# A change to a kernel

A Trainium2 kernel in Tile. Each change is traced through the code before it is run; then its result is given, and at the end why.

## The inputs

From the reference program:

~~~python
kernel_name = 'mk_adj_preln_d4_adj_128_70de87'
~~~

The reference program's inputs, by name, type and shape:

~~~text
x: float32 [64, 256, 128]
adj: float32 [64, 256, 256]
L0_gnn_Wq: float32 [128, 128]
L0_gnn_bq: float32 [128]
L0_gnn_Wk: float32 [128, 128]
L0_gnn_bk: float32 [128]
L0_gnn_Wv: float32 [128, 128]
L0_gnn_bv: float32 [128]
L0_gnn_Wo: float32 [128, 128]
L0_gnn_bo: float32 [128]
L1_gnn_W_pre: float32 [128, 128]
L1_gnn_a_snd: float32 [128]
L1_gnn_a_rec: float32 [128]
L2_gnn_W0: float32 [128, 128]
L2_gnn_a_src0: float32 [4, 32]
L2_gnn_a_dst0: float32 [4, 32]
L2_gnn_W1: float32 [128, 128]
L2_gnn_a_src1: float32 [4, 32]
L2_gnn_a_dst1: float32 [4, 32]
L3_gnn_W1: float32 [256, 128]
L3_gnn_b1: float32 [128]
L3_gnn_g1: float32 [128]
L3_gnn_be1: float32 [128]
L3_gnn_W2: float32 [256, 128]
L3_gnn_b2: float32 [128]
L3_gnn_g2: float32 [128]
L3_gnn_be2: float32 [128]
~~~

## The kernel

This version passes the check below. Parts that the changes do not touch are left out, as marked.

~~~python
from contextlib import ExitStack
import concourse.bass as bass
import concourse.tile as tile
from concourse import mybir
# ... lines 5 to 10 stand in the diff
P = 128
D = 128
N = 256
# ... lines 14 to 28 stand in the diff
    W0, a_src0, a_dst0, W1, a_src1, a_dst1,
    L3W1, L3b1, L3g1, L3be1, L3W2, L3b2, L3g2, L3be2,
    out,
):
    nc = tc.nc
    V, S, G, T = nc.vector, nc.scalar, nc.gpsimd, nc.tensor
    NBATCH = x.shape[0]
    const = ctx.enter_context(tc.tile_pool(name="const", bufs=1))
    big = ctx.enter_context(tc.tile_pool(name="big", bufs=2))
    work = ctx.enter_context(tc.tile_pool(name="work", bufs=1))
    small = ctx.enter_context(tc.tile_pool(name="small", bufs=2))
    edge = ctx.enter_context(tc.tile_pool(name="edge", bufs=2))
    dram = ctx.enter_context(tc.tile_pool(name="dram", bufs=1, space=bass.MemoryType.DRAM))
    psum_w = ctx.enter_context(tc.tile_pool(name="psum_w", bufs=2, space=bass.MemoryType.PSUM))
    psum = ctx.enter_context(tc.tile_pool(name="psum", bufs=3, space=bass.MemoryType.PSUM))
    psum_a = ctx.enter_context(tc.tile_pool(name="psum_a", bufs=1, space=bass.MemoryType.PSUM))
    def ct(shape, name):
        return const.tile(shape, F32, tag=name, name=name)
    def pt():
        return psum.tile([P, 512], F32, tag="pt", name="pt")
    def load(src, name):
        t = ct(list(src.shape), name)
        nc.sync.dma_start(t, src)
        return t
    def load_row(src, name):
        t = ct([P, D], name)
        nc.sync.dma_start(t, src[None, :].to_broadcast([P, D]))
        return t
    def load_col(src, name):
        t = ct([P, 1], name)
        nc.sync.dma_start(t, src[:, None])
        return t
    ident = ct([P, P], "ident")
    make_identity(nc, ident)
    ones = ct([P, N], "ones")
    V.memset(ones, 1.0)
    m_half = ct([P, NB], "m_half")
    V.memset(m_half, -0.5)
    eps_c = ct([P, 1], "eps")
    V.memset(eps_c, EPS)
    def load_t(src, name):
        raw = work.tile([P, P], F32, tag="wraw", name="wraw", bufs=2)
        nc.sync.dma_start(raw, src)
        p = pt()
        T.transpose(p[:, :P], raw, ident)
        t = ct([P, P], name)
        V.tensor_copy(t, p[:, :P])
        return t
    wq_t, wk_t, wv_t, wo_t = load_t(Wq, "wq"), load_t(Wk, "wk"), load_t(Wv, "wv"), load_t(Wo, "wo")
    bq_c, bk_c = load_col(bq, "bq"), load_col(bk, "bk")
    bv_r, bo_r = load_row(bv, "bv"), load_row(bo, "bo")
    wpre = load(W_pre, "wpre")
    arec = load_col(a_rec, "arec")
    asnd_c = load_col(a_snd, "asnd_c")
    asnd = ct([P, P], "asnd")
    V.tensor_copy(asnd, asnd_c.to_broadcast([P, P]))
    head_rows = ct([P, HEADS], "head_rows")
    V.memset(head_rows, 1.0)
    G.affine_select(out=head_rows, in_=head_rows, compare_op=ALU.is_ge, fill=0.0,
                    base=0, pattern=[[-HD, HEADS]], channel_multiplier=1)
    G.affine_select(out=head_rows, in_=head_rows, compare_op=ALU.is_ge, fill=0.0,
                    base=HD - 1, pattern=[[HD, HEADS]], channel_multiplier=-1)
    eye = ct([P, NB, N], "eye")
    V.memset(eye, 0.0)
    for nb in range(NB):
        V.tensor_copy(eye[:, nb, nb * P:(nb + 1) * P], ident)
    neg_eye = ct([P, NB, N], "neg_eye")
    V.tensor_scalar(neg_eye, eye, -1.0, None, op0=ALU.mult)
    low_eye = ct([P, NB, N], "low_eye")
# ... lines 98 to 104 left out
    def gat_weights(W, a_src, a_dst, n):
        dst = load_heads(a_dst, f"dst{n}")
        dst_b = ct([P, K, P], f"dstb{n}")
        V.tensor_copy(dst_b, dst[:, :, None].to_broadcast([P, K, P]))
        return load(W, f"w{n}"), load_heads(a_src, f"src{n}"), dst_b
    gat0 = gat_weights(W0, a_src0, a_dst0, 0)
    gat1 = gat_weights(W1, a_src1, a_dst1, 1)
    w1a, w1b = load(L3W1[0:D, :], "w1a"), load(L3W1[D:2 * D, :], "w1b")
    w2a, w2b = load(L3W2[0:D, :], "w2a"), load(L3W2[D:2 * D, :], "w2b")
    b1_r, g1_r, be1_r = load_row(L3b1, "b1"), load_row(L3g1, "g1"), load_row(L3be1, "be1")
    b2_r, g2_r, be2_r = load_row(L3b2, "b2"), load_row(L3g2, "g2"), load_row(L3be2, "be2")
    def rows(r):
        return r[:, None, :].to_broadcast([P, NB, D])
    def stats(t):
        st = small.tile([P, NB, 6], F32, tag="st", name="st")
        mv = small.tile([P, NB, 2], F32, tag="mv", name="mv", bufs=4)
        for nb in range(NB):
            V.bn_stats(st[:, nb, :], t[:, nb, :])
            V.bn_aggr(mv[:, nb, :], st[:, nb, :])
        return mv
    def normalised(t, o):
        mv = stats(t)
        yield
        rs = small.tile([P, NB], F32, tag="rs", name="rs")
        V.tensor_scalar(rs, mv[:, :, 1], EPS, None, op0=ALU.add)
        G.tensor_tensor(rs, rs, m_half, op=ALU.pow)
        yield
        yield
        for nb in range(NB):
            V.tensor_scalar(o[:, nb, :], t[:, nb, :], mv[:, nb, 0:1], rs[:, nb:nb + 1],
                            op0=ALU.subtract, op1=ALU.mult)
        yield
    def transposed(t, o, func=AF.Copy):
        p = pt()
        for nb in range(NB):
            T.transpose(p[:, nb * P:(nb + 1) * P], t[:, nb, :], ident)
        yield
        S.activation(o, p[:, :N], func)
        yield
    def ln_relu_t(t, o=None):
        xn = work.tile([P, NB, D], F32, tag="xn", name="xn")
        yield from normalised(t, xn)
        if o is None:
            o = work.tile([P, N], F32, tag="hT", name="hT")
        yield from transposed(xn, o, AF.Relu)
        return o
    def mm(o, lhsT, rhs, start=True, stop=True):
        T.matmul(o, lhsT=lhsT, rhs=rhs, start=start, stop=stop)
    def tokens(hT, w):
        p = pt().rearrange("p (a d) -> p a d", a=4)[:, :NB, :]
        for nb in range(NB):
            mm(p[:, nb, :], hT[:, nb * P:(nb + 1) * P], w)
        return p
    def shifted_exp(e):
        mx = small.tile([P, 8], F32, tag="mx", name="mx")
        V.tensor_reduce(mx, e, axis=AX.X, op=ALU.max)
# ... lines 161 to 167 left out
        for mb in range(NB):
# ... lines 169 to 177 left out
        pc = pt()[:, :8 * width].rearrange("p (h d) -> p h d", h=8)
# ... lines 179 to 185 left out
        qT = work.tile([P, N], F32, tag="qT", name="qT")
        kT = work.tile([P, N], F32, tag="kT", name="kT")
# ... lines 188 to 190 left out
        pv = tokens(hT, wv_t)
        mask = work.tile([P, NB, N], F32, tag="mask", name="mask")
# ... lines 193 to 196 left out
        va = work.tile([P, NB, HEADS, HD + 1], F32, tag="va", name="va")
        V.memset(va[:, :, :, HD:HD + 1], 1.0)
        for nb in range(NB):
# ... lines 200 to 206 left out
        cx = work.tile([P, NB, D], F32, tag="cx", name="cx")
        for nb in range(NB):
            e = big.tile([P, 8, N], F32, tag="e", name="e")
            for h in range(0, HEADS, 4):
                ps = psum_w.tile([P, 4, N], F32, tag="ps", name="ps")
# ... lines 212 to 229 left out
        cT = work.tile([P, N], F32, tag="cT", name="cT")
        yield from transposed(cx, cT)
        po = tokens(cT, wo_t)
        V.tensor_tensor(xt, xt, rows(bo_r), op=ALU.add)
        yield
        V.tensor_tensor(xt, xt, po, op=ALU.add)
# ... lines 236 to 241 left out
        V.tensor_tensor(mk, adT, neg_eye, op=ALU.is_gt)
        off = work.tile([P, NB, N], F32, tag="mask", name="off")
        V.tensor_scalar(off, mk, 1.0, BIG, op0=ALU.subtract, op1=ALU.mult)
# ... lines 245 to 249 left out
        for nb in range(NB):
# ... lines 251 to 254 left out
        lo = work.tile([P, NB, N], F32, tag="lo", name="lo")
        for nb in range(NB):
            V.tensor_scalar(lo[:, nb, :], pe[:, :N], er[:, nb:nb + 1], None, op0=ALU.add)
        yield
        V.scalar_tensor_tensor(lo, lo, SLOPE, lo, op0=ALU.mult, op1=ALU.max)
        V.tensor_tensor(lo, lo, off, op=ALU.add)
        yield
        mx = small.tile([P, NB], F32, tag="mx1", name="mx1")
        z = small.tile([P, NB], F32, tag="z1", name="z1")
        V.tensor_reduce(mx, lo, axis=AX.X, op=ALU.max)
# ... lines 265 to 269 left out
        V.tensor_reduce(z, lo, axis=AX.X, op=ALU.add)
        V.reciprocal(z, z)
        V.tensor_tensor(lo, lo, mk, op=ALU.mult)
        gs = work.tile([P, NB, D], F32, tag="gs", name="gs")
        V.tensor_tensor(gs, ph, z[:, :, None].to_broadcast([P, NB, D]), op=ALU.mult)
        yield
        po = pt().rearrange("p (a d) -> p a d", a=4)[:, :NB, :]
        for sb in range(NB):
# ... lines 278 to 280 left out
        V.tensor_tensor(xt, xt, po, op=ALU.add)
        yield
    def gat(hT, off, weights):
        W, src, dst_b = weights
# ... lines 285 to 290 left out
        wa = work.tile([P, NB, K, KD + 1], F32, tag="wa", name="wa")
        V.memset(wa[:, :, :, KD:KD + 1], 1.0)
        for nb in range(NB):
# ... lines 294 to 296 left out
        for nb in range(NB):
# ... lines 298 to 301 left out
        ps = psum_w.tile([P, K, N], F32, tag="ps", name="pst")
# ... lines 303 to 306 left out
        for nb in range(NB):
# ... lines 308 to 310 left out
        V.scalar_tensor_tensor(e, e, SLOPE, e, op0=ALU.mult, op1=ALU.max)
        yield
        for nb in range(NB):
# ... lines 314 to 318 left out
        pc = yield from weighted_sums(eT, lambda h, jb: wa[:, jb, h % K, :], KD + 1)
# ... lines 320 to 324 left out
        ex = work.tile([P, NB, D], F32, tag="ex", name="ex")
        V.tensor_scalar(ex, o, 0.0, None, op0=ALU.min)
# ... lines 327 to 329 left out
        V.tensor_scalar(ex, ex, 1.0, None, op0=ALU.subtract)
        V.scalar_tensor_tensor(o, o, 0.0, ex, op0=ALU.max, op1=ALU.add)
        yield
        return o
    def pair(shape, name, pool=const):
        return [pool.tile(shape, F32, tag=f"{name}{u}", name=f"{name}{u}") for u in range(2)]
    xin, ad_, x3, adT_ = (pair([P, NB, D], "xin"), pair([P, NB, N], "ad"),
                          pair([P, NB, D], "x3"), pair([P, NB, N], "adT"))
    hT3_, aj_, rs_ = pair([P, N], "hT3"), pair([P, NB, D], "aj"), pair([P, NB, N], "rsij")
# ... lines 339 to 346 left out
        xt, ad, adT, hT3, aj, rs = x3[u], ad_[u], adT_[u], hT3_[u], aj_[u], rs_[u]
        G.tensor_copy(xt, xin[u])
        p = pt()
        for nb in range(NB):
# ... lines 351 to 353 left out
        hT = yield from ln_relu_t(xt)
        yield from mha(hT, ad, xt)
        hT = yield from ln_relu_t(xt)
        yield from attention(hT, adT, xt)
        off = work.tile([P, NB, N], F32, tag="mask", name="off2")
        V.tensor_tensor(off, ad, low_eye, op=ALU.is_gt)
        V.tensor_scalar(off, off, 1.0, BIG, op0=ALU.subtract, op1=ALU.mult)
        hT = yield from ln_relu_t(xt)
        g1 = yield from gat(hT, off, gat0)
        g1T = work.tile([P, N], F32, tag="cT", name="g1T")
        yield from transposed(g1, g1T)
        g2 = yield from gat(g1T, off, gat1)
        V.tensor_tensor(xt, xt, g2, op=ALU.add)
        yield from ln_relu_t(xt, hT3)
        cen = []
        for w, bias in ((w1a, None), (w1b, b1_r)):
# ... lines 370 to 381 left out
        cj, ci = cen
        bi = work.tile([P, NB, D], F32, tag="bi", name="bi")
        V.tensor_tensor(bi, ci, rows(g1_r), op=ALU.mult)
        nc.sync.dma_start(rows_d[u].rearrange("(a p) d -> p a d", p=P), bi)
        V.tensor_tensor(aj, cj, rows(g1_r), op=ALU.mult)
        cjT = work.tile([P, N], F32, tag="cjT", name="cjT")
        ciT = work.tile([P, N], F32, tag="ciT", name="ciT")
        yield from transposed(cj, cjT)
        yield from transposed(ci, ciT)
        sj = work.tile([P, N], F32, tag="sj", name="sj")
        si = work.tile([P, N], F32, tag="si", name="si")
        S.activation(sj, cjT, AF.Square)
        S.activation(si, ciT, AF.Square)
        V.tensor_scalar(ciT, ciT, 2.0, None, op0=ALU.mult)
        yield
        pg = pt().rearrange("p (a n) -> p a n", a=NB)
        for jb in range(NB):
# ... lines 399 to 403 left out
        vr = work.tile([P, NB, N], F32, tag="lo", name="vr")
# ... lines 405 to 410 left out
    def edges(b, u):
# ... lines 412 to 422 left out
        def reduce(n):
# ... lines 424 to 428 left out
            for jb in range(NB):
                mm(agg[g * SG:(g + 1) * SG, n // P, :], dg[:, jb, r * SG:(r + 1) * SG],
                   msgs[n // IC][jb][:, n % IC, :],
                   start=r == 0 and jb == 0, stop=r == SG - 1 and jb == NB - 1)
        start(0)
        yield
        for c in range(N // IC + 1):
            if c + 1 < N // IC:
                start(c + 1)
            for i in range(0, NB * IC, 4):
                if c < N // IC:
                    jb, i0 = divmod(i, IC)
                    ms = msgs[c][jb]
                    for k in range(i0, i0 + 4):
                        n = c * IC + k
                        V.scalar_tensor_tensor(ms[:, k, :], ms[:, k, :], rs[:, jb, n:n + 1], be1_r,
                                               op0=ALU.mult, op1=ALU.add)
                    if i0 + 4 == IC:
                        S.activation(ms, ms, AF.Gelu)
                if c > 0:
                    for k in range(i // 2, i // 2 + 2):
                        reduce((c - 1) * IC + k)
                yield
        ag = work.tile([P, NB, D], F32, tag="ag", name="ag")
        S.activation(ag, agg, AF.Copy)
        yield
        aT = work.tile([P, N], F32, tag="aT", name="aT")
        yield from transposed(ag, aT)
        pu = pt().rearrange("p (a d) -> p a d", a=4)[:, :NB, :]
        for nb in range(NB):
            ns = slice(nb * P, (nb + 1) * P)
            mm(pu[:, nb, :], hT3[:, ns], w2a, stop=False)
            mm(pu[:, nb, :], aT[:, ns], w2b, start=False)
        yield
        uu = work.tile([P, NB, D], F32, tag="uu", name="uu")
        V.tensor_tensor(uu, pu, rows(b2_r), op=ALU.add)
        un = work.tile([P, NB, D], F32, tag="un", name="un")
        yield from normalised(uu, un)
        V.tensor_tensor(un, un, rows(g2_r), op=ALU.mult)
        V.tensor_tensor(un, un, rows(be2_r), op=ALU.add)
        V.tensor_tensor(un, un, xt, op=ALU.add)
        nc.sync.dma_start(out[b].rearrange("(a p) d -> p a d", p=P), un)
    def run(steps):
        n = 0
        for _ in steps:
            n += 1
        return n
    def together(first, n_first, second, n_second):
        done = 0
        for i in range(n_first):
            next(first, None)
            while done * n_first < (i + 1) * n_second:
                next(second, None)
                done += 1
        run(first)
        run(second)
    assert NBATCH % 2 == 0 and NBATCH >= 4
    n_edges = (N // IC + 1) * NB * IC // 4
    load_batch(0, 0)
    load_batch(1, 1)
    n_nodes = run(nodes(0))
    with tc.For_i(0, NBATCH - 2, 2) as i:
        for u in range(2):
            load_batch(i + (u + 2), u)
# ... lines 493 to 498 stand in the diff
        'L3_gnn_W1', 'L3_gnn_b1', 'L3_gnn_g1', 'L3_gnn_be1', 'L3_gnn_W2', 'L3_gnn_b2', 'L3_gnn_g2',
        'L3_gnn_be2']
def kernel(**inputs):
    import numpy as _np
    import concourse.bacc as _bacc
    import concourse.tile as _tile
    from concourse import mybir as _mybir
    from concourse.bass_utils import run_bass_kernel_spmd as _run
    nc = _bacc.Bacc("TRN2", target_bir_lowering=False, num_devices=1)
    arrays, args = {}, []
    for name in _INS:
        a = _np.ascontiguousarray(inputs[name])
        arrays[f"in_{name}_dram"] = a
        args.append(nc.dram_tensor(f"in_{name}_dram", a.shape, _mybir.dt.from_np(a.dtype), kind="ExternalInput").ap())
    shape = tuple(inputs["x"].shape)
    args.append(nc.dram_tensor("out_0_dram", shape, _mybir.dt.float32, kind="ExternalOutput").ap())
    with _tile.TileContext(nc) as tc:
        gnn_stack_kernel(tc, *args)
    r = _run(nc, [arrays], core_ids=[0])
    return r.results[0]["out_0_dram"]
~~~

## The check

Each version is built for the chip and then run in the instruction-level simulator with its race detector on. The run must end, and the outputs must be finite and agree with the reference within bounds. A version can fail by a data race, a semaphore race, a deadlock, NaN or inf, wrong values, a read of memory that it has not written, or a refusal by the build. The simulator fills memory that was never written with NaN and refuses most reads of bytes that still belong to an earlier tile. Tile gives a tile its slot at its first write; tiles of one tag take their slots in the order in which the code first writes them, while other ready work may be reordered; a deadlock over slots is found when the kernel is built.

## Change 1, to the kernel above

~~~diff
--- before.py
+++ after.py
@@ -5,6 +5,9 @@
 from concourse.masks import make_identity
 from concourse._compat import with_exitstack
 F32 = mybir.dt.float32
+BF16 = mybir.dt.bfloat16
+F16 = mybir.dt.float16
+I32 = mybir.dt.int32
 AF = mybir.ActivationFunctionType
 ALU = mybir.AluOpType
 AX = mybir.AxisListType
@@ -14,15 +17,711 @@
 NB = N // P
 HEADS = 8
 HD = D // HEADS
+RG, HG = 4, HEADS // 4
+IC, SG = 16, 32
 K = 4
 KD = D // K
-IC = 16
-SG = 32
+SLOTS, MAXES = 36, 40
+CS = 4
+CHUNKS = SLOTS // CS
+LAG = 1
 EPS = 1e-5
 SLOPE = 0.2
 BIG = 1e30
 @with_exitstack
-def gnn_stack_kernel(
+def listed_pairs(
+    ctx: ExitStack,
+    tc: tile.TileContext,
+    x, adj, Wq, bq, Wk, bk, Wv, bv, Wo, bo, W_pre, a_snd, a_rec,
+    W0, a_src0, a_dst0, W1, a_src1, a_dst1,
+    L3W1, L3b1, L3g1, L3be1, L3W2, L3b2, L3g2, L3be2,
+    out, flag,
+):
+    nc = tc.nc
+    V, S, G, T = nc.vector, nc.scalar, nc.gpsimd, nc.tensor
+    NBATCH = x.shape[0]
+    const = ctx.enter_context(tc.tile_pool(name="const", bufs=1))
+    big = ctx.enter_context(tc.tile_pool(name="big", bufs=2))
+    work = ctx.enter_context(tc.tile_pool(name="work", bufs=1))
+    small = ctx.enter_context(tc.tile_pool(name="small", bufs=2))
+    edge = ctx.enter_context(tc.tile_pool(name="edge", bufs=2))
+    dram = ctx.enter_context(tc.tile_pool(name="dram", bufs=1, space=bass.MemoryType.DRAM))
+    psum_u = ctx.enter_context(tc.tile_pool(name="psum_u", bufs=2, space=bass.MemoryType.PSUM))
+    psum = ctx.enter_context(tc.tile_pool(name="psum", bufs=3, space=bass.MemoryType.PSUM))
+    psum_a = ctx.enter_context(tc.tile_pool(name="psum_a", bufs=1, space=bass.MemoryType.PSUM))
+    def ct(shape, name):
+        return const.tile(shape, F32, tag=name, name=name)
+    def pt():
+        return psum.tile([P, 512], F32, tag="pt", name="pt")
+    def load(src, name):
+        t = ct(list(src.shape), name)
+        nc.sync.dma_start(t, src)
+        return t
+    def load_row(src, name):
+        t = ct([P, D], name)
+        nc.sync.dma_start(t, src[None, :].to_broadcast([P, D]))
+        return t
+    def load_col(src, name):
+        t = ct([P, 1], name)
+        nc.sync.dma_start(t, src[:, None])
+        return t
+    ident = ct([P, P], "ident")
+    make_identity(nc, ident)
+    ident_b = const.tile([P, P], BF16, tag="ident_b", name="ident_b")
+    V.tensor_copy(ident_b, ident)
+    ident_n = const.tile([P, P], BF16, tag="ident_n", name="ident_n")
+    V.tensor_scalar(ident_n, ident, -BIG, None, op0=ALU.mult)
+    ones = ct([P, N], "ones")
+    V.memset(ones, 1.0)
+    m_half = ct([P, NB], "m_half")
+    V.memset(m_half, -0.5)
+    eps_c = ct([P, 1], "eps")
+    V.memset(eps_c, EPS)
+    def load_t(src, name):
+        raw = work.tile([P, P], F32, tag="wraw", name="wraw", bufs=2)
+        nc.sync.dma_start(raw, src)
+        p = pt()
+        T.transpose(p[:, :P], raw, ident)
+        t = ct([P, P], name) if name else work.tile([P, P], F32, tag="wraw_t", name="wraw_t", bufs=1)
+        V.tensor_copy(t, p[:, :P])
+        return t
+    def by_heads(src, bias, first, name):
+        p = load_t(src, None)
+        t = ct([P, HG, RG * 32], name)
+        V.memset(t, 0.0)
+        V.tensor_copy(t.rearrange("p a (r c) -> p (a r) c", c=32)[:, :, 1:1 + HD],
+                      p.rearrange("p (h d) -> p h d", d=HD))
+        c = ct([P, HG], name + "_b")
+        V.memset(c, 0.0)
+        for h in range(HEADS):
+            a, r = divmod(h, RG)
+            V.memset(c[32 * r:32 * r + 1, a:a + 1], first)
+            nc.sync.dma_start(c[32 * r + 1:32 * r + 1 + HD, a:a + 1], bias[h * HD:(h + 1) * HD][:, None])
+        return t, c
+    wq_p, bq_p = by_heads(Wq, bq, 0.0, "wq")
+    wk_p, bk_p = by_heads(Wk, bk, -1.0, "wk")
+    wv_t, wo_t = load_t(Wv, "wv"), load_t(Wo, "wo")
+    va = ct([P, NB, HEADS, 32], "va")
+    V.memset(va, 0.0)
+    V.memset(va[:, :, :, 0:1], 1.0)
+    tiny = ct([P, 32], "tiny")
+    V.memset(tiny, 0.0)
+    V.memset(tiny[:, 0:1], 1e-8)
+    mx_p = ct([P, NB, HG, RG, 32], "mx_p")
+    V.memset(mx_p, 0.0)
+    bv_r, bo_r = load_row(bv, "bv"), load_row(bo, "bo")
+    wpre, wsnd = ct([P, D + 1], "wpre"), ct([P, P], "wsnd")
+    nc.sync.dma_start(wpre[:, :D], W_pre)
+    wpre_t = load_t(W_pre, None)
+    a_c = work.tile([P, 2], F32, tag="a_c", name="a_c")
+    nc.sync.dma_start(a_c[:, 0:1], a_snd[:, None])
+    nc.sync.dma_start(a_c[:, 1:2], a_rec[:, None])
+    wa_p = pt()
+    T.matmul(wa_p[:, :2], lhsT=wpre_t, rhs=a_c, start=True, stop=True)
+    V.tensor_copy(wsnd, wa_p[:, 0:1].to_broadcast([P, P]))
+    V.tensor_copy(wpre[:, D:], wa_p[:, 1:2])
+    eye = work.tile([P, NB, N], F32, tag="off321", name="eye")
+    V.memset(eye, 0.0)
+    for nb in range(NB):
+        V.tensor_copy(eye[:, nb, nb * P:(nb + 1) * P], ident)
+    neg_eye, low_eye = ct([P, NB, N], "neg_eye"), ct([P, NB, N], "low_eye")
+    V.tensor_scalar(neg_eye, eye, -1.0, None, op0=ALU.mult)
+    V.tensor_scalar(low_eye, eye, -3e38, None, op0=ALU.mult)
+    lane = ct([P, 6], "lane")
+    sub1, sub2, snd, rcv, rcv1, rcv5 = (lane[:, c:c + 1] for c in range(6))
+    lane_t = work.tile([6, P], F32, tag="lane_t", name="lane_t")
+    lane_v = work.tile([1, 6, P], F32, tag="off321", name="lane_v")
+    V.memset(lane_v, 0.0)
+    for k in range(K):
+        at = lambda c, o, n: lane_v[:, c, 32 * k + o:32 * k + o + n]
+        V.memset(at(0, 1, 2), -1.0)
+        V.memset(at(0, 4, 2), -1.0)
+        V.memset(at(1, 2, 1), -1.0)
+        V.memset(at(1, 5, 1), -1.0)
+        V.memset(at(2, 0, 3), 1.0)
+        for c in (3, 4, 5):
+            V.memset(at(c, 3, 3), 1.0)
+        V.memset(at(4, 6, 2), -1.0)
+        V.memset(at(5, 6, 2), -5.0)
+    nc.sync.dma_start(lane_t, lane_v.rearrange("o c p -> o (c p)"))
+    lane_p = pt()
+    T.transpose(lane_p[:, :6], lane_t, ident[:6, :6])
+    V.tensor_copy(lane, lane_p[:, :6])
+    mrows = {}
+    for st in "12":
+        mrows[st] = const.tile([P, NB, P], BF16, tag="mrows" + st, name="mrows" + st)
+        V.memset(mrows[st], 0.0)
+    def gat_weights(W, a_src, a_dst, n):
+        st = work.tile([P, P], F32, tag="wraw", name="st", bufs=2)
+        V.memset(st, 0.0)
+        for k in range(K):
+            for c, a in ((0, a_dst), (3, a_src)):
+                for s in range(3):
+                    nc.sync.dma_start(st[k * KD:(k + 1) * KD, 32 * k + c + s:32 * k + c + s + 1], a[k, :][:, None])
+        w_t = load_t(W, None)
+        p = pt()
+        T.matmul(p[:, :P], lhsT=w_t, rhs=st, start=True, stop=True)
+        r = ct([P, P], f"wr{n}")
+        V.tensor_copy(r, p[:, :P])
+        return load(W, f"w{n}"), r
+    gat0 = gat_weights(W0, a_src0, a_dst0, 0)
+    gat1 = gat_weights(W1, a_src1, a_dst1, 1)
+    w2a, w2b = load(L3W2[0:D, :], "w2a"), load(L3W2[D:2 * D, :], "w2b")
+    b1_r, g2_r, be2_r = load_row(L3b1, "b1"), load_row(L3g2, "g2"), load_row(L3be2, "be2")
+    g1_c, be1_c, b2_c = load_col(L3g1, "g1"), load_col(L3be1, "be1"), load_col(L3b2, "b2")
+    def centred(t, o):
+        s = small.tile([P, 1], F32, tag="wsum", name="wsum")
+        V.tensor_reduce(s, t, axis=AX.X, op=ALU.add)
+        V.tensor_scalar(s, s, 1.0 / D, None, op0=ALU.mult)
+        V.tensor_scalar(o, t, s, None, op0=ALU.subtract)
+    w1c, w1s = [], []
+    for h in range(2):
+        w1 = work.tile([P, D], F32, tag="wraw", name="w1raw", bufs=2)
+        nc.sync.dma_start(w1, L3W1[h * D:(h + 1) * D, :])
+        w1c.append(ct([P, D], f"w1c{h}"))
+        centred(w1, w1c[h])
+    centred(b1_r, b1_r)
+    bound, bsq = ct([P, D], "bound"), work.tile([P, D], F32, tag="wraw", name="bsq", bufs=2)
+    for h in range(2):
+        sq = work.tile([P, D], F32, tag="wraw_t", name="wsq", bufs=1)
+        V.tensor_tensor(sq, w1c[h], w1c[h], op=ALU.mult)
+        p = pt()
+        T.matmul(p[:, :D], lhsT=ones[:, :P], rhs=sq, start=True, stop=True)
+        o = (bound, bsq)[h]
+        S.activation(o, p[:, :D], AF.Sqrt, scale=D * 1.01)
+    V.tensor_tensor(bound, bound, bsq, op=ALU.add)
+    S.activation(bsq, b1_r, AF.Abs)
+    V.tensor_tensor(bound, bound, bsq, op=ALU.add)
+    V.tensor_scalar(bound, bound, 1e-30, 1e30, op0=ALU.max, op1=ALU.min)
+    V.tensor_single_scalar(bound.bitcast(I32), bound.bitcast(I32), 0x7F800000, op=ALU.bitwise_and)
+    power = work.tile([P, D], F32, tag="wraw_t", name="power", bufs=1)
+    scales = []
+    for n, (m, c) in enumerate(((-1.0, 268.0 * 2 ** 23), (1.0, -14.0 * 2 ** 23))):
+        V.tensor_copy(power, bound.bitcast(I32))
+        V.tensor_scalar(power, power, m, c, op0=ALU.mult, op1=ALU.add)
+        t = ct([P, D], f"scale{n}")
+        V.tensor_copy(t.bitcast(I32), power)
+        scales.append(t)
+    up_r, down_r = scales
+    for h in range(2):
+        w1s.append(ct([P, D], f"w1s{h}"))
+        V.tensor_tensor(w1s[h], w1c[h], up_r, op=ALU.mult)
+    V.tensor_tensor(b1_r, b1_r, up_r, op=ALU.mult)
+    def column(r, name):
+        p = pt()
+        T.transpose(p[:, :P], r, ident)
+        c = ct([P, 1], name)
+        V.tensor_copy(c, p[:, 0:1])
+        return c
+    b1_c, down_c, down2_c = column(b1_r, "b1_c"), column(down_r, "down_c"), ct([P, 1], "down2_c")
+    V.tensor_scalar(down2_c, down_c, 2.0, None, op0=ALU.mult)
+    V.tensor_tensor(g1_c, g1_c, down_c, op=ALU.mult)
+    key = const.tile([P, N], I32, tag="key", name="key")
+    G.iota(key, pattern=[[-1, N]], base=N + 1, channel_multiplier=0)
+    V.tensor_single_scalar(key, key, 22, op=ALU.logical_shift_left)
+    key_f = key.bitcast(F32)
+    code_i = work.tile([P, NB], I32, tag="code_i", name="code_i")
+    code = ct([P, NB], "code")
+    G.iota(code_i, pattern=[[-P, NB]], base=N + 1, channel_multiplier=-1)
+    V.tensor_copy(code, code_i)
+    ident_h = const.tile([P, P], F16, tag="ident_h", name="ident_h")
+    V.tensor_copy(ident_h, ident)
+    over = ct([P, NB], "over")
+    V.memset(over, 0.0)
+    def rows(r):
+        return r[:, None, :].to_broadcast([P, NB, D])
+    def wt(shape, name, st, dtype=F32, **kw):
+        return work.tile(shape, dtype, tag=name + st, name=name + st, **kw)
+    def sm(shape, name, st):
+        return small.tile(shape, F32, tag=name + st, name=name + st)
+    def stats(t, st):
+        bs, mv = sm([P, NB, 6], "bs", st), sm([P, NB, 2], "mv", st)
+        for nb in range(NB):
+            V.bn_stats(bs[:, nb, :], t[:, nb, :])
+            V.bn_aggr(mv[:, nb, :], bs[:, nb, :])
+        return mv
+    def normalised(t, o, st):
+        mv = stats(t, st)
+        rs = sm([P, NB], "rs", st)
+        V.tensor_scalar(rs, mv[:, :, 1], EPS, None, op0=ALU.add)
+        G.tensor_tensor(rs, rs, m_half, op=ALU.pow)
+        yield
+        for nb in range(NB):
+            V.tensor_scalar(o[:, nb, :], t[:, nb, :], mv[:, nb, 0:1], rs[:, nb:nb + 1],
+                            op0=ALU.subtract, op1=ALU.mult)
+        yield
+    def transposed(t, o, func=AF.Copy):
+        p = pt()
+        for nb in range(NB):
+            T.transpose(p[:, nb * P:(nb + 1) * P], t[:, nb, :], ident)
+        S.activation(o, p[:, :N], func)
+        yield
+    def ln_relu_t(t, st, o=None):
+        xn = wt([P, NB, D], "xn", st)
+        yield from normalised(t, xn, st)
+        if o is None:
+            o = wt([P, N], "hT", st)
+        yield from transposed(xn, o, AF.Relu)
+        return o
+    def mm(o, lhsT, rhs, start=True, stop=True):
+        return T.matmul(o, lhsT=lhsT, rhs=rhs, start=start, stop=stop)
+    def tokens(hT, w):
+        p = pt().rearrange("p (a d) -> p a d", a=4)[:, :NB, :]
+        for nb in range(NB):
+            mm(p[:, nb, :], hT[:, nb * P:(nb + 1) * P], w)
+        return p
+    def mha(hT, ad, adT, xt, st):
+        mask, maskT = wt([P, NB, N], "mask", st, BF16), wt([P, NB, N], "maskT", st, BF16)
+        V.tensor_scalar(mask, ad, 0.0, None, op0=ALU.is_equal)
+        V.tensor_scalar(maskT, adT, 0.0, None, op0=ALU.is_equal)
+        qT, kT = wt([P, HG, N], "qT", st), wt([P, HG, N], "kT", st)
+        p = pt().rearrange("p (a n) -> p a n", a=HG)
+        for a in range(HG):
+            mm(p[:, a], wq_p[:, a], hT)
+        for a in range(HG):
+            V.tensor_scalar(qT[:, a], p[:, a], bq_p[:, a:a + 1], HD ** -0.5, op0=ALU.add, op1=ALU.mult)
+        yield
+        p = pt().rearrange("p (a n) -> p a n", a=HG)
+        for a in range(HG):
+            mm(p[:, a], wk_p[:, a], hT)
+        for a in range(HG):
+            S.activation(kT[:, a], p[:, a], AF.Identity, bias=bk_p[:, a:a + 1])
+        yield
+        pv = tokens(hT, wv_t)
+        for nb in range(NB):
+            V.tensor_tensor(va[:, nb, :, 1:1 + HD], pv[:, nb, :].rearrange("p (h d) -> p h d", h=HEADS),
+                            bv_r.rearrange("p (h d) -> p h d", h=HEADS), op=ALU.add)
+        yield
+        def head(t, r, a, nb=None):
+            return t[32 * r:32 * (r + 1), a, :] if nb is None else t[32 * r:32 * (r + 1), a, nb * P:(nb + 1) * P]
+        for nb in range(NB):
+            for r in range(0, RG, 2):
+                ps = psum_u.tile([P, 2, HG, N], F32, tag="up", name="ps")
+                for j in range(2):
+                    mm(ps[:, j], ident_n, mask[:, nb:nb + 1, :].to_broadcast([P, HG, N]), stop=False)
+                for a in range(HG):
+                    for j in range(2):
+                        mm(ps[:, j, a], head(qT, r + j, a, nb), head(kT, r + j, a), start=False, stop=a == HG - 1)
+                V.tensor_reduce(mx_p[:, nb, :, r:r + 2, 0].rearrange("p a r -> p r a"), ps, axis=AX.X, op=ALU.max)
+                yield
+        pm = pt().rearrange("p (a n) -> p a n", a=HG)
+        for nb in range(NB):
+            for a in range(HG):
+                T.transpose(pm[:, a, nb * P:(nb + 1) * P], mx_p[:, nb, a].rearrange("p r c -> p (r c)"), ident)
+        V.tensor_tensor(qT, qT, pm, op=ALU.add)
+        yield
+        cn = wt([P, HG, N], "cn", st)
+        for nb in range(NB):
+            e = big.tile([P, RG, HG, N], F32, tag="e", name="e", bufs=1)
+            for r in range(0, RG, 2):
+                ps = psum_u.tile([P, 2, HG, N], F32, tag="up", name="ps")
+                for j in range(2):
+                    mm(ps[:, j], ident_n, maskT[:, nb:nb + 1, :].to_broadcast([P, HG, N]), stop=False)
+                for a in range(HG):
+                    for j in range(2):
+                        mm(ps[:, j, a], head(kT, r + j, a, nb), head(qT, r + j, a), start=False, stop=a == HG - 1)
+                S.activation(e[:, r:r + 2], ps, AF.Exp)
+            yield
+            pc = pt().rearrange("p (a n) -> p a n", a=HG)
+            for a in range(HG):
+                for r in range(RG):
+                    mm(pc[32 * r:32 * (r + 1), a, :], tiny, e[:, r, a, :])
+            cz = wt([P, HG, N], "cz", st)
+            S.activation(cz, pc, AF.Copy)
+            yield
+            for r in range(RG):
+                G.tensor_tensor(e[:, r], e[:, r], adT[:, nb:nb + 1, :].to_broadcast([P, HG, N]), op=ALU.mult)
+            yield
+            if nb == 1:
+                G.tensor_tensor(cz, cz, cn, op=ALU.add)
+            pc = pt().rearrange("p (a n) -> p a n", a=HG)
+            for a in range(HG):
+                for r in range(RG):
+                    mm(pc[32 * r:32 * (r + 1), a, :], va[:, nb, a * RG + r, :], e[:, r, a, :])
+            V.tensor_tensor(cn, cz, pc, op=ALU.add)
+            yield
+        pn = pt().rearrange("p (b h c) -> p b h c", b=NB, h=HEADS)
+        for nb in range(NB):
+            for a in range(HG):
+                T.transpose(pn[:, nb, a * RG:(a + 1) * RG].rearrange("p h c -> p (h c)"),
+                            cn[:, a, nb * P:(nb + 1) * P], ident)
+        z = sm([P, NB, HEADS], "z", st)
+        V.reciprocal(z, pn[:, :, :, 0])
+        cx = wt([P, NB, D], "cx", st)
+        for nb in range(NB):
+            V.tensor_tensor(cx[:, nb].rearrange("p (h d) -> p h d", h=HEADS), pn[:, nb, :, 1:1 + HD],
+                            z[:, nb, :, None].to_broadcast([P, HEADS, HD]), op=ALU.mult)
+        yield
+        cT = wt([P, N], "cT", st)
+        yield from transposed(cx, cT)
+        G.tensor_tensor(xt, xt, rows(bo_r), op=ALU.add)
+        po = tokens(cT, wo_t)
+        V.tensor_tensor(xt, xt, po, op=ALU.add)
+        yield
+    def attention(hT, adT, xt, st):
+        off = wt([P, NB, N], "off", st, BF16)
+        V.tensor_tensor(off, adT, neg_eye, op=ALU.is_le)
+        p = pt()
+        for nb in range(NB):
+            mm(p[:, nb * (D + 1):(nb + 1) * (D + 1)], hT[:, nb * P:(nb + 1) * P], wpre)
+        yield
+        g = wt([P, NB, D + 1], "g", st)
+        S.activation(g.rearrange("p a d -> p (a d)"), p[:, :NB * (D + 1)], AF.Copy)
+        yield
+        pe = pt().rearrange("p (a n) -> p a n", a=NB)
+        mm(pe, ident_n, off, stop=False)
+        for nb in range(NB):
+            mm(pe[:, nb, :], wsnd, hT, start=False, stop=nb == NB - 1)
+        mx = sm([P, NB], "mx1", st)
+        V.tensor_reduce(mx, pe, axis=AX.X, op=ALU.max)
+        lo = wt([P, NB, N], "lo", st)
+        for nb in range(NB):
+            S.activation(lo[:, nb, :], pe[:, nb, :], AF.Identity, bias=g[:, nb, D:])
+        yield
+        V.scalar_tensor_tensor(lo, lo, SLOPE, lo, op0=ALU.mult, op1=ALU.max)
+        V.scalar_tensor_tensor(mx, mx, -1.0, g[:, :, D], op0=ALU.mult, op1=ALU.subtract)
+        V.scalar_tensor_tensor(mx, mx, SLOPE, mx, op0=ALU.mult, op1=ALU.min)
+        yield
+        z = sm([P, NB], "z1", st)
+        for nb in range(NB):
+            S.activation(lo[:, nb, :], lo[:, nb, :], AF.Exp, bias=mx[:, nb:nb + 1], accum_out=z[:, nb:nb + 1])
+        yield
+        V.reciprocal(z, z)
+        gs = wt([P, NB, D], "gs", st)
+        V.tensor_tensor(gs, g[:, :, :D], z[:, :, None].to_broadcast([P, NB, D]), op=ALU.mult)
+        yield
+        po = pt().rearrange("p (a d) -> p a d", a=4)[:, :NB, :]
+        for sb in range(NB):
+            for rb in range(NB):
+                mm(po[:, sb, :], lo[:, rb, sb * P:(sb + 1) * P], gs[:, rb, :], start=rb == 0, stop=rb == NB - 1)
+        yield
+        V.tensor_tensor(xt, xt, po, op=ALU.add)
+        yield
+    def gat(hT, off, offT, weights, st):
+        W, wr = weights
+        p = pt()
+        mm(p[:, :N], wr, hT)
+        for nb in range(NB):
+            mm(p[:, N + nb * P:N + (nb + 1) * P], hT[:, nb * P:(nb + 1) * P], W)
+        yield
+        h1, x1 = wt([P, N], "h1", st, BF16), wt([P, N], "x1", st)
+        wa = wt([P, NB, D], "wa", st)
+        S.activation(h1, p[:, :N], AF.Copy)
+        S.activation(wa.rearrange("p b d -> p (b d)"), p[:, N:], AF.Copy)
+        V.scalar_tensor_tensor(x1, h1, sub1, p[:, :N], op0=ALU.mult, op1=ALU.add)
+        yield
+        V.tensor_copy(h1, x1)
+        V.scalar_tensor_tensor(x1, h1, sub2, x1, op0=ALU.mult, op1=ALU.add)
+        ys, ym = wt([P, N], "ys", st, BF16), wt([P, N], "ym", st, BF16)
+        yt = [wt([P, N], f"yt{c}", st, BF16) for c in range(2)]
+        V.tensor_scalar(ys, x1, rcv, snd, op0=ALU.mult, op1=ALU.add)
+        V.tensor_scalar(yt[0], x1, snd, rcv1, op0=ALU.mult, op1=ALU.add)
+        S.activation(yt[1], x1, AF.Identity, scale=snd, bias=rcv5)
+        yield
+        def head(t, k, nb=None):
+            return t[32 * k:32 * (k + 1), :] if nb is None else t[32 * k:32 * (k + 1), nb * P:(nb + 1) * P]
+        m = sm([P, K, NB], "m2", st)
+        for k in range(0, K, 2):
+            ps = psum_u.tile([P, 2, NB, N], F32, tag="up", name="ps")
+            for j in range(2):
+                mm(ps[:, j], ident_n, off, stop=False)
+            for nb in range(NB):
+                for j in range(2):
+                    mm(ps[:, j, nb], head(ys, k + j, nb), head(yt[0], k + j), start=False, stop=nb == NB - 1)
+            V.tensor_reduce(m[:, k:k + 2], ps, axis=AX.X, op=ALU.max)
+            yield
+        mr = mrows[st].rearrange("p b (k c) -> p k b c", k=K)
+        V.scalar_tensor_tensor(m, m, SLOPE, m, op0=ALU.mult, op1=ALU.max)
+        V.tensor_copy(mr[:, :, :, 6], m)
+        V.tensor_tensor(mr[:, :, :, 7], m, mr[:, :, :, 6], op=ALU.subtract)
+        yield
+        p = pt()
+        for nb in range(NB):
+            mm(p[:, nb * P:(nb + 1) * P], mrows[st][:, nb], ident_b)
+        V.tensor_tensor(ym, ys, p[:, :N], op=ALU.add)
+        yield
+        y = big.tile([P, K, NB, N], F32, tag="y" + st, name="y" + st, bufs=1)
+        for k in range(K):
+            ps = psum_u.tile([P, 2, NB, N], F32, tag="up", name="ps")
+            for c in range(2):
+                mm(ps[:, c], ident_n, offT, stop=False)
+            for nb in range(NB):
+                for c in range(2):
+                    mm(ps[:, c, nb], head(yt[c], k, nb), head(ym, k), start=False, stop=nb == NB - 1)
+            S.activation(y[:, k], ps[:, 0], AF.Copy)
+            V.scalar_tensor_tensor(y[:, k], ps[:, 1], SLOPE, y[:, k], op0=ALU.mult, op1=ALU.max)
+            if k % 2:
+                S.activation(y[:, k - 1:k + 1], y[:, k - 1:k + 1], AF.Exp)
+            yield
+        pc = pt().rearrange("p (a n) -> p a n", a=2)
+        for a in range(2):
+            for nb in range(NB):
+                for k in range(K):
+                    ks = slice(k * KD, (k + 1) * KD)
+                    mm(pc[ks, a, :], wa[:, nb, ks] if a == 0 else ones[:, ks], y[:, k, nb, :],
+                       start=nb == 0, stop=nb == NB - 1)
+        yield
+        nd = wt([P, 2, N], "nd", st)
+        S.activation(nd, pc, AF.Copy)
+        yield
+        pn = pt().rearrange("p (a b d) -> p a b d", a=2, b=NB)
+        for a in range(2):
+            for nb in range(NB):
+                T.transpose(pn[:, a, nb, :], nd[:, a, nb * P:(nb + 1) * P], ident)
+        yield
+        z = sm([P, NB, K], "zg", st)
+        pz = pn[:, 1].rearrange("p b (k d) -> p b k d", k=K)
+        V.reciprocal(z, pz[:, :, :, 0])
+        o = wt([P, NB, D], "o", st)
+        V.tensor_tensor(o.rearrange("p b (k d) -> p b k d", k=K), pn[:, 0].rearrange("p b (k d) -> p b k d", k=K),
+                        z[:, :, :, None].to_broadcast([P, NB, K, KD]), op=ALU.mult)
+        yield
+        ex = wt([P, NB, D], "ex", st)
+        G.tensor_scalar(ex, o, 0.0, None, op0=ALU.min)
+        yield
+        S.activation(ex, ex, AF.Exp)
+        G.tensor_scalar(o, o, 0.0, 1.0, op0=ALU.max, op1=ALU.subtract)
+        yield
+        V.tensor_tensor(o, o, ex, op=ALU.add)
+        yield
+        return o
+    def several(shape, name, pool=const, dtype=F32, n=2):
+        return [pool.tile(shape, dtype, tag=f"{name}{u}", name=f"{name}{u}") for u in range(n)]
+    x1_, x2_, ad_, adT_ = (several([P, NB, D], "x1", n=3), several([P, NB, D], "x2", n=3),
+                           several([P, NB, N], "ad"), several([P, NB, N], "adT"))
+    off_, offT_, g1T_ = (several([P, NB, N], "off", dtype=BF16), several([P, NB, N], "offT", dtype=BF16),
+                         several([P, N], "g1T"))
+    hT3_, ag_ = several([P, N], "hT3"), several([P, N], "ag", n=1) * 2
+    cj_, ci_ = several([P, 2, NB, D], "cj", dtype=F16), several([P, 2, N], "ci", dtype=F16)
+    code_d, ws_d = several([SLOTS, N], "code_d", dram, F16), several([2 * SLOTS, N], "ws_d", dram)
+    def first(b):
+        xt, ad, adT = x1_[b % 3], ad_[b % 2], adT_[b % 2]
+        nc.sync.dma_start(xt, x[b].rearrange("(a p) d -> p a d", p=P))
+        nc.sync.dma_start(ad, adj[b].rearrange("(a p) m -> p a m", p=P))
+        yield
+        p = pt()
+        for nb in range(NB):
+            for mb in range(NB):
+                T.transpose(p[:, mb * N + nb * P:mb * N + (nb + 1) * P], ad[:, nb, mb * P:(mb + 1) * P], ident)
+        S.activation(adT.rearrange("p a n -> p (a n)"), p, AF.Copy)
+        yield
+        hT = yield from ln_relu_t(xt, "0")
+        yield from mha(hT, ad, adT, xt, "0")
+    def second(b):
+        xt, ad, adT = x1_[b % 3], ad_[b % 2], adT_[b % 2]
+        hT = yield from ln_relu_t(xt, "1")
+        yield from attention(hT, adT, xt, "1")
+        for a, o in ((ad, off_[b % 2]), (adT, offT_[b % 2])):
+            V.tensor_tensor(o, a, low_eye, op=ALU.is_le)
+        yield
+        hT = yield from ln_relu_t(xt, "1")
+        g1 = yield from gat(hT, off_[b % 2], offT_[b % 2], gat0, "1")
+        yield from transposed(g1, g1T_[b % 2])
+    def third(b):
+        u = b % 2
+        xt, x2, hT3 = x1_[b % 3], x2_[b % 3], hT3_[u]
+        ad = wt([P, NB, N], "ad", "2")
+        nc.sync.dma_start(ad, adj[b].rearrange("(a p) m -> p a m", p=P))
+        g2 = yield from gat(g1T_[u], off_[u], offT_[u], gat1, "2")
+        V.tensor_tensor(x2, xt, g2, op=ALU.add)
+        yield
+        yield from ln_relu_t(x2, "2", hT3)
+        p = pt()
+        for jb in range(NB):
+            mm(p[:, jb * D:(jb + 1) * D], hT3[:, jb * P:(jb + 1) * P], w1s[0])
+        mm(p[:, N:], w1s[1], hT3)
+        yield
+        cj, ci = cj_[u].rearrange("p s a d -> p s (a d)"), ci_[u]
+        S.activation(cj[:, 0], p[:, :N], AF.Copy)
+        S.activation(ci[:, 0], p[:, N:], AF.Identity, bias=b1_c)
+        ciT = wt([P, N], "ciT", "2")
+        V.tensor_scalar(ciT, p[:, N:], b1_c, down2_c, op0=ALU.add, op1=ALU.mult)
+        V.tensor_tensor(cj[:, 1], p[:, :N], cj[:, 0], op=ALU.subtract)
+        V.scalar_tensor_tensor(ci[:, 1], p[:, N:], b1_c, ci[:, 0], op0=ALU.add, op1=ALU.subtract)
+        yield
+        p = pt()
+        mm(p[:, :N], w1c[0], hT3)
+        cjT = wt([P, N], "cjT", "2")
+        S.activation(cjT, p[:, :N], AF.Copy)
+        yield
+        sj, si = wt([P, N], "o", "2"), wt([P, N], "xn", "2")
+        S.activation(sj, cjT, AF.Square)
+        S.activation(si, ciT, AF.Square, scale=0.5)
+        yield
+        pg = pt().rearrange("p (a n) -> p a n", a=NB)
+        for ib in range(NB):
+            cols = slice(ib * P, (ib + 1) * P)
+            mm(pg[:, ib, :], ones[:, :P], sj, stop=False)
+            mm(pg[:, ib, :], si[:, cols], ones, start=False, stop=False)
+            mm(pg[:, ib, :], ciT[:, cols], cjT, start=False)
+        yield
+        rs = wt([P, NB, N], "nd", "2")
+        V.tensor_scalar(rs, pg, 1.0 / D, 0.0, op0=ALU.mult, op1=ALU.max)
+        yield
+        S.activation(rs, rs, AF.Sqrt, bias=eps_c)
+        yield
+        V.reciprocal(rs, rs)
+        yield
+        V.scalar_tensor_tensor(rs, ad, 0.0, rs, op0=ALU.not_equal, op1=ALU.mult)
+        planes = [wt([P, NB, N], f"pl{n}", "2") for n in range(3)]
+        tmp, tops = wt([P, NB, N], "mb", "2"), wt([P, NB, N], "tops", "2").bitcast(I32)
+        adi, rsi = ad.bitcast(I32), rs.bitcast(I32)
+        V.scalar_tensor_tensor(tmp, ad, 0.0, key_f[:, None, :].to_broadcast([P, NB, N]),
+                               op0=ALU.not_equal, op1=ALU.mult)
+        yield
+        def bits(o, t, a, op0, c, op1):
+            V.tensor_scalar(o, t, a, c, op0=op0, op1=op1)
+        def joined(o, a, c, op, d):
+            V.scalar_tensor_tensor(o, a, c, d, op0=op, op1=ALU.bitwise_or)
+        SHR, SHL, AND, LOW = ALU.logical_shift_right, ALU.logical_shift_left, ALU.bitwise_and, 0x3FFFFF
+        joined(planes[0].bitcast(I32), adi, LOW, AND, tmp.bitcast(I32))
+        joined(planes[1].bitcast(I32), rsi, LOW, AND, tmp.bitcast(I32))
+        yield
+        bits(tops, adi, 22, SHR, 10, SHL)
+        joined(tops, rsi, 22, SHR, tops)
+        V.tensor_tensor(planes[2].bitcast(I32), tops, tmp.bitcast(I32), op=ALU.bitwise_or)
+        yield
+        best = wt([P, 3, NB, MAXES], "best", "2")
+        for n in range(3):
+            for nb in range(NB):
+                for r in range(0, MAXES, 8):
+                    V.max(best[:, n, nb, r:r + 8], planes[n][:, nb])
+                    if r + 8 < MAXES:
+                        V.match_replace(planes[n][:, nb], best[:, n, nb, r:r + 8], planes[n][:, nb], 0.0)
+                    yield
+        found = best.rearrange("p n a s -> p n (a s)").bitcast(I32)
+        part = wt([P, 2, NB * MAXES], "part", "2", I32)
+        pair = wt([P, NB, 3, SLOTS], "pair", "2")
+        def slots(t):
+            return t.rearrange("p (a s) -> p a s", a=NB)[:, :, :SLOTS]
+        bits(part[:, 0], found[:, 0], 22, SHR, 0x3FF, AND)
+        V.tensor_copy(pair[:, :, 0], slots(part[:, 0]))
+        V.tensor_tensor(over, over, best[:, 0, :, SLOTS], op=ALU.max)
+        yield
+        for n, a in enumerate((10, 0)):
+            bits(part[:, n], found[:, 2], a, SHR, 22, SHL)
+            joined(pair[:, :, 1 + n].bitcast(I32), slots(found[:, n]), LOW, AND, slots(part[:, n]))
+        yield
+        p = pt()
+        for nb in range(NB):
+            T.transpose(p[:3 * SLOTS, nb * P:(nb + 1) * P], pair[:, nb].rearrange("p c s -> p (c s)"), ident)
+        code16 = wt([SLOTS, N], "code16", "2", F16)
+        rows_t = wt([3 * SLOTS, N], "rows", "2")
+        V.tensor_copy(code16, p[:SLOTS, :N])
+        S.activation(rows_t, p[:3 * SLOTS, :N], AF.Copy)
+        nc.sync.dma_start(code_d[u], code16)
+        nc.sync.dma_start(ws_d[u], rows_t[SLOTS:])
+        yield
+    def load_chunk(b, c):
+        u = b % 2
+        cb = edge.tile([P, CS * N], F16, tag="cb", name="cb", bufs=3)
+        wb, rb = (edge.tile([P, CS * N], F32, tag=t, name=t, bufs=3) for t in ("wb", "rb"))
+        for t, src, row in ((cb, code_d[u], 0), (rb, ws_d[u], SLOTS), (wb, ws_d[u], 0)):
+            row += c * CS
+            nc.sync.dma_start(t, src[row:row + CS].rearrange("s n -> (s n)")[None].to_broadcast([P, CS * N]))
+        return cb, wb, rb
+    def edges(b, loads):
+        u = b % 2
+        agg = psum_a.tile([P, N], F32, tag="agg", name="agg")
+        msgs = {}
+        def chosen(cb):
+            oh = edge.tile([P, NB, CS * N], F16, tag="oh", name="oh", bufs=2)
+            for jb in range(NB):
+                V.tensor_scalar(oh[:, jb], cb, code[:, jb:jb + 1], None, op0=ALU.is_equal)
+            return oh
+        mm(agg, w2a, hT3_[u], stop=False)
+        oh = chosen(loads[0][0])
+        for c in range(CHUNKS + LAG):
+            if c < CHUNKS:
+                _, wb, rb = loads.pop(0)
+                ps = psum_u.tile([P, 2, 2, N], F32, tag="up", name="up")
+                for h in range(2):
+                    for n in range(2):
+                        for jb in range(NB):
+                            mm(ps[:, h], cj_[u][:, n, jb, :], oh[:, jb, h * 2 * N:(h + 1) * 2 * N],
+                               start=n == 0 and jb == 0, stop=False)
+                    for n in range(2):
+                        mm(ps[:, h], ident_h, ci_[u][:, n, None, :].to_broadcast([P, 2, N]), start=False, stop=n == 1)
+                    yield
+                ms = msgs[c] = edge.tile([P, CS, N], F32, tag="ms", name="ms", bufs=3)
+                msf = ms.rearrange("p s n -> p (s n)")
+                V.tensor_tensor(msf, ps.rearrange("p h s n -> p (h s n)"), rb, op=ALU.mult)
+                S.activation(msf, msf, AF.Gelu, bias=be1_c, scale=g1_c)
+                G.tensor_tensor(msf, msf, wb, op=ALU.mult)
+                if c + 3 < CHUNKS:
+                    loads.append(load_chunk(b, c + 3))
+                elif b + 1 < NBATCH:
+                    loads.append(load_chunk(b + 1, c + 3 - CHUNKS))
+                if c + 1 < CHUNKS:
+                    oh = chosen(loads[0][0])
+                yield
+            if c >= LAG:
+                for s in range(CS):
+                    mm(agg, w2b, msgs[c - LAG][:, s], start=False, stop=c - LAG == CHUNKS - 1 and s == CS - 1)
+                    if s % 2:
+                        yield
+        S.activation(ag_[u], agg, AF.Identity, bias=b2_c)
+        yield
+    def fourth(b):
+        xt, ag = x2_[b % 3], ag_[b % 2]
+        yield
+        uu = work.tile([P, NB, D], F32, tag="uu", name="uu")
+        p = pt()
+        for nb in range(NB):
+            T.transpose(p[:, nb * P:(nb + 1) * P], ag[:, nb * P:(nb + 1) * P], ident)
+        V.tensor_copy(uu.rearrange("p a d -> p (a d)"), p[:, :N])
+        yield
+        un = work.tile([P, NB, D], F32, tag="un", name="un")
+        yield from normalised(uu, un, "3")
+        V.tensor_tensor(un, un, rows(g2_r), op=ALU.mult)
+        V.tensor_tensor(un, un, rows(be2_r), op=ALU.add)
+        V.tensor_tensor(un, un, xt, op=ALU.add)
+        nc.sync.dma_start(out[b].rearrange("(a p) d -> p a d", p=P), un)
+    def run(steps):
+        n = 0
+        for _ in steps:
+            n += 1
+        return n
+    def together(main, n_main, others):
+        done = [0] * len(others)
+        for i in range(n_main):
+            next(main, None)
+            for k, (gen, n, lo, hi) in enumerate(others):
+                while i >= lo and done[k] * (hi - lo) < (i + 1 - lo) * n and done[k] <= n:
+                    next(gen, None)
+                    done[k] += 1
+        run(main)
+        for gen, *_ in others:
+            run(gen)
+    assert NBATCH >= 3
+    n_steps = 5 * CHUNKS
+    n_first = run(first(0))
+    n_second = run(second(0))
+    run(first(1))
+    n_third = run(third(0))
+    run(second(1))
+    run(first(2))
+    loads = [load_chunk(0, c) for c in range(3)]
+    for b in range(NBATCH):
+        others = []
+        if b > 0:
+            others.append((fourth(b - 1), 6, 1, 12))
+        if b + 1 < NBATCH:
+            others.append((third(b + 1), n_third, 0, n_steps - 16))
+        if b + 2 < NBATCH:
+            others.append((second(b + 2), n_second, 0, n_steps))
+        if b + 3 < NBATCH:
+            others.append((first(b + 3), n_first, 0, n_steps))
+        together(edges(b, loads), n_steps, others)
+    run(fourth(NBATCH - 1))
+    p = pt()
+    for nb in range(NB):
+        T.transpose(p[:1, nb * P:(nb + 1) * P], over[:, nb:nb + 1], ident)
+    most = small.tile([1, 1], F32, tag="most", name="most")
+    V.tensor_reduce(most, p[:1, :N], axis=AX.X, op=ALU.max)
+    nc.sync.dma_start(flag, most)
+@with_exitstack
+def every_pair(
     ctx: ExitStack,
     tc: tile.TileContext,
     x, adj, Wq, bq, Wk, bk, Wv, bv, Wo, bo, W_pre, a_snd, a_rec,
@@ -493,6 +1192,18 @@
             together(edges(i + u, u), n_edges, nodes(1 - u), n_nodes)
     together(edges(NBATCH - 2, 0), n_edges, nodes(1), n_nodes)
     run(edges(NBATCH - 1, 1))
+@with_exitstack
+def gnn_stack_kernel(ctx: ExitStack, tc: tile.TileContext, *args):
+    nc = tc.nc
+    dram = ctx.enter_context(tc.tile_pool(name="flag_d", bufs=1, space=bass.MemoryType.DRAM))
+    flag = dram.tile([1, 1], F32, tag="flag", name="flag")
+    listed_pairs(tc, *args, flag)
+    pool = ctx.enter_context(tc.tile_pool(name="flag_s", bufs=1))
+    over = pool.tile([1, 1], I32, tag="over", name="over")
+    nc.sync.dma_start(over, flag.bitcast(I32))
+    more = nc.values_load(over, min_val=0, max_val=2**31 - 1, skip_runtime_bounds_check_because="any bits")
+    with tc.If(more > 0):
+        every_pair(tc, *args)
 _INS = ['x', 'adj', 'L0_gnn_Wq', 'L0_gnn_bq', 'L0_gnn_Wk', 'L0_gnn_bk', 'L0_gnn_Wv', 'L0_gnn_bv',
         'L0_gnn_Wo', 'L0_gnn_bo', 'L1_gnn_W_pre', 'L1_gnn_a_snd', 'L1_gnn_a_rec',
         'L2_gnn_W0', 'L2_gnn_a_src0', 'L2_gnn_a_dst0', 'L2_gnn_W1', 'L2_gnn_a_src1', 'L2_gnn_a_dst1',
~~~

### Trace

1. Hunks in order.
   - New dtype names BF16, F16 and I32.
   - New constants: `RG, HG = 4, 2`, `SLOTS, MAXES = 36, 40`, `CS = 4`, `CHUNKS = 9`, `LAG = 1`; IC and SG move.
   - A whole new kernel `listed_pairs` with its own pools. PSUM tags are `up` (2 slots of 2 banks), `pt` (3 of 1) and `agg` (1). New DRAM tiles are `code_d` and `ws_d`.
   - The old kernel is renamed `every_pair`.
   - A new `gnn_stack_kernel` runs `listed_pairs`, loads `flag`, and runs `every_pair` under `tc.If(more > 0)`.

2. Space. PSUM needs 2·2 + 3 + 1 = 8 banks, exactly the eight available. SBUF per partition: const is about 54 KB (fixed weights 26.5 KB, the `several` tiles 27.6 KB). `big` is 3·8192 = 24,576. `edge` is 6144 + 24,576 + 8192 + 12,288 = 51,200. `work` is about 65.5 KB (st 0: 14.3, st 1: 15.9, st 2: 28, rest 7.2). `small` is near 1.5 KB. The total is about 197,000 against about 212,800 bytes, a margin above 15 KB. `listed_pairs` has its own exit stack, so its pools close before `every_pair` opens its own.

3. `pt` slots. Can the interleaved generators hold more than three? A slot is held over a `yield` only in `attention` (`p`, `po`), `gat` (`p`, `pc`, `pn`) and `third` (`p`, `pg`), one at a time each. `first` reads each `pt` tile before its next yield, and so does `fourth`. The worst case is one for `third`, one for `second` and one transient: three. In `gat`, `nd` drains `pc` before `pn` is written. No cycle forms.

4. `up` slots. `edges` holds `ps` over the two `h` yields. The other users (`mha`, `gat`) reduce or activate theirs before yielding. One held plus one transient makes two. `agg` has one slot: `S.activation(ag_[u], agg, ...)` is emitted before the next `mm(agg, w2a, ...)`. Closed.

5. `edges` trips. At c=0, `loads.pop(0)` takes chunk 0, whose `cb` was already consumed by `chosen`. Its `rb` and `wb` are read, then chunk 3 is loaded into the freed slot, and `oh` is built for chunk 1. At c=5 chunk 8 is loaded. At c=6 `load_chunk(b + 1, 0)` runs. At c=9 only the reduction of chunk 8 remains, with stop at s=3. Yields are 9·3 + 9·2 = 45 = `n_steps`, then one more after `ag`.

6. Does chunk 0 of b+1 get read before `third(b+1)` writes `code_d`? `third` has lo 0, hi 29, so its n-th step falls at i=28, and its last yield follows the two DMA stores. The load at c=6 runs in the call after 3 + 25 + 2 = 30 yields, i=30. The stores are emitted first, so Tile sees a plain read-after-write through DRAM. The prologue runs `third(0)` before its three loads. Holds.

7. Rotating tiles during `edges(b)`. `first(b+3)` writes `x1_[b%3]`, while `second(b+2)` and `third(b+1)` use the other two. `ad_[(b+1)%2]` is overwritten by `first(b+3)`, while `second(b+2)` reads `ad_[b%2]`; `third` reloads its own `ad`. `off_`, `g1T_`, `hT3_`, `cj_` and `ci_` alternate with readers on the other parity. The single `ag` is read by `fourth(b-1)` by about i=12 and written at the end. Work tags made by `wt` carry the stage digit, and `uu` and `un` are used by `fourth` alone, so stages do not collide.

8. Sorting keys. `key` is (257−n)<<22, from 0x40400000 (3.0) down to 0x00800000, the smallest normal, so all are distinct positive floats. The payload sits in the low 22 bits, so all three planes order alike. `tops` uses 20 bits. Recovery by `>>10 <<22` and `<<22` drops the key bits. Empty entries are zero in every plane, since `rs` and `tmp` are multiplied by `ad != 0`. The 37th entry, `best[:, 0, :, SLOTS]`, sets `over`; positive float bits are positive as an integer, so a fuller row takes `every_pair`, which rewrites `out`.

9. Index codes. `code` is 257−128·nb−p, matching the key, and values up to 257 are exact in F16. An empty slot has code 0, a zero column, `rb` = 0, and its Gelu is multiplied by `wb` = 0. Row order: `ws_d` rows 0–35 come from `pair[:, :, 1]` (adjacency), 36–71 from `rs`; `wb` reads at 0 and `rb` at `SLOTS`. Agrees.

10. F16 range. Bound exponent E gives up = 2^(141−E), so values stay below about 2^15, under the F16 maximum. hi+lo planes keep about 22 bits. `g1_c` takes `down`, and `ciT` uses `down2` with `scale=0.5` for the square, giving |ci|², |cj|² and 2·ci·cj. The bit arithmetic in `power` is on multiples of 2^23, exact in fp32.

11. PSUM groups. In `mha`, `ps[:, j]` is one bank: the mask matmul starts it, and the head matmuls accumulate with start=False. The Trainium skill says a `first_mm` clears the bank's bits over the written quadrants; here only one start reaches each bank. Concurrent row tiles r and r+1 go to separate banks, which its warning on row tiles asks for. `pc` writes are column tiles in distinct quadrants, and groups in one quadrant run one after another. In `gat` the a=0 groups finish before a=1 starts.

12. Never-written memory. `mx_p`, `va`, `mrows`, `st` and the by-heads weights are memset whole, then partly overwritten. `lane_t` is filled by DMA from all of `lane_v`. `eye` and `lane_v` share `off321`, with `eye` read before `lane_v` is written. `rows_t` is written on 108 partitions and stored from 36.

13. `gat` algebra. Rows 0–2 and 3–5 split the scores into three bf16 parts, `x1` being fp32. Rows 6–7 carry −m and −5m, so max(y−m, 0.2(y−5m)) equals leaky(y)−m. Excluded entries become −1e30 or −2e29, and Exp gives 0. The diagonal stays admitted by `low_eye`, so `z` is not zero. In `mha` an empty row gives finite values, with the 1e-8 term keeping the denominator positive.

14. Operand legality. No GpSimd operand is in PSUM, and no Vector instruction has two PSUM inputs. Engine start partitions are multiples of 32. Two shapes are loose: the DMA of a [1, 768] view into `lane_t` [6, 128], and a [P, 512] moving operand into `ps[:, h]` of [P, 2, 256]. Element counts match; whether the builder insists on equal shapes is not printed, so this stays a residual risk, as does `values_load`.

15. Weighing. No certain fault was met. The riskiest new access is the prefetch of batch b+1's chunk from `code_d`, closed by the `n_steps - 16` bound of `third`. Remaining doubt lies in builder shape checks and in numeric tolerance. The forecast is a pass.

Verdict before the run: it passes the check (chance of passing: 77 in 100).

### Result

The version passed the check. It also gave the right result on a Trainium2 chip.

## Why change 1 passed

A near version produced NaN or inf:

~~~text
NonfiniteError: code_d1_439 has 131072 nan elements, 100%
~~~

From that version to this one:

~~~diff
--- before.py
+++ after.py
@@ -488,5 +488,5 @@
     def several(shape, name, pool=const, dtype=F32, n=2):
         return [pool.tile(shape, dtype, tag=f"{name}{u}", name=f"{name}{u}") for u in range(n)]
-    x1_, x2_, ad_, adT_ = (several([P, NB, D], "x1", n=3), several([P, NB, D], "x2"),
+    x1_, x2_, ad_, adT_ = (several([P, NB, D], "x1", n=3), several([P, NB, D], "x2", n=3),
                            several([P, NB, N], "ad"), several([P, NB, N], "adT"))
     off_, offT_, g1T_ = (several([P, NB, N], "off", dtype=BF16), several([P, NB, N], "offT", dtype=BF16),
@@ -520,5 +520,5 @@
     def third(b):
         u = b % 2
-        xt, x2, hT3 = x1_[b % 3], x2_[u], hT3_[u]
+        xt, x2, hT3 = x1_[b % 3], x2_[b % 3], hT3_[u]
         ad = wt([P, NB, N], "ad", "2")
         nc.sync.dma_start(ad, adj[b].rearrange("(a p) m -> p a m", p=P))
@@ -610,5 +610,5 @@
         V.tensor_copy(code16, p[:SLOTS, :N])
         S.activation(rows_t, p[:3 * SLOTS, :N], AF.Copy)
-        nc.sync.dma_start(code_d[u], code16); print('store',b)
+        nc.sync.dma_start(code_d[u], code16)
         nc.sync.dma_start(ws_d[u], rows_t[SLOTS:])
         yield
@@ -643,4 +643,5 @@
                     for n in range(2):
                         mm(ps[:, h], ident_h, ci_[u][:, n, None, :].to_broadcast([P, 2, N]), start=False, stop=n == 1)
+                    yield
                 ms = msgs[c] = edge.tile([P, CS, N], F32, tag="ms", name="ms", bufs=3)
                 msf = ms.rearrange("p s n -> p (s n)")
@@ -651,9 +652,7 @@
                     loads.append(load_chunk(b, c + 3))
                 elif b + 1 < NBATCH:
-                    loads.append(load_chunk(b + 1, c + 3 - CHUNKS)); print('load',b+1,c)
+                    loads.append(load_chunk(b + 1, c + 3 - CHUNKS))
                 if c + 1 < CHUNKS:
                     oh = chosen(loads[0][0])
-                yield
-                yield
                 yield
             if c >= LAG:
@@ -665,5 +664,5 @@
         yield
     def fourth(b):
-        xt, hT3, ag = x2_[b % 2], hT3_[b % 2], ag_[b % 2]
+        xt, ag = x2_[b % 3], ag_[b % 2]
         yield
         uu = work.tile([P, NB, D], F32, tag="uu", name="uu")
@@ -687,5 +686,5 @@
         done = [0] * len(others)
         for i in range(n_main):
-            print(i,end=' ');next(main, None)
+            next(main, None)
             for k, (gen, n, lo, hi) in enumerate(others):
                 while i >= lo and done[k] * (hi - lo) < (i + 1 - lo) * n and done[k] <= n:
@@ -714,5 +713,4 @@
         if b + 3 < NBATCH:
             others.append((first(b + 3), n_first, 0, n_steps))
-        print('B',b,n_steps,n_first,n_second,n_third)
         together(edges(b, loads), n_steps, others)
     run(fourth(NBATCH - 1))
~~~

The weak point is the prefetch across batches. In `edges(b, loads)`, `load_chunk(b + 1, c + 3 - CHUNKS)` reads `code_d[u]`, which `third(b + 1)` must already have stored. Tile orders accesses as the code emits them, so a read emitted before its store gets no wait on it. That rule comes from the code and the language.

`third` makes 66 yields inside lo 0, hi 45 − 16 = 29. Its 65th and 66th steps run at i=28, after the `edges` call of that i; the 66th emits `nc.sync.dma_start(code_d[u], code16)`. In the passing version one `yield` stands inside `for h in range(2)`, so the c=6 load follows 3 + 25 + 2 = 30 yields and is emitted at i=30, two trips later.

The near version kept all three yields after the load. The same load then followed 3 + 25 = 28 yields and was emitted at i=28, ahead of the store. The message fits: `code_d1` is batch 1's tile, never written at b=0, and 131072 = 128 · 4 · 256 is one chunk spread over the partitions, all NaN. Both versions have 45 main steps; only the place of two yields decides the order of this load and store.

The trace in hindsight. The forecast was right. Step 6 decided it: load at i=30, the last `third` step at i=28; both recount correctly. Step 15 names only one of the two needed conditions in "closed by the `n_steps - 16` bound of `third`": that bound also stands in the near version that failed, where load and store both fall at i=28 with the load first. The `yield` inside the `h` loop supplies the two-trip margin. Step 7 never checks `x2_`, which `fourth(b-1)` reads at i=8 after `third(b+1)` has written its own at i=7; `x2_[b % 3]` keeps them apart. The pass settles step 14's doubts on builder shape checks and `values_load`. Step 3 assumed slot behaviour that the build bore out. No step rested on left-out lines.

To carry over. When generators are interleaved by hand and one prefetches from a DRAM tile another stores, count the yields before the load and before the store, and the call order within a trip; moving a yield past the load can reverse them with the step total unchanged.
